# A change to a kernel

A Trainium2 kernel in Tile. Each change is traced through the code before it is run; then its result is given, and at the end why.

## The inputs

From the reference program:

~~~python
kernel_name = 'mk_seq_preln_d2_jaxref_r8_53b847'
~~~

The reference program's inputs, by name, type and shape:

~~~text
L0_attn_x: float32 [4, 1024, 128]
L0_attn_W_kv: float32 [128, 32]
L0_attn_g_kv: float32 [32]
L0_attn_W_kdec: float32 [32, 128]
L0_attn_W_vdec: float32 [32, 128]
L0_attn_W_q: float32 [128, 64]
L0_attn_W_qdec: float32 [64, 128]
L0_attn_W_krope: float32 [128, 512]
L0_attn_W_qrope: float32 [64, 512]
L0_attn_W_o: float32 [128, 128]
L0_ffn_router_w: float32 [128, 8]
L0_ffn_router_b: float32 [8]
L0_ffn_w1: float32 [8, 128, 1024]
L0_ffn_w2: float32 [8, 512, 128]
L1_attn_Wqkv: float32 [384, 128]
L1_attn_bqkv: float32 [384]
L1_attn_Wout: float32 [128, 128]
L1_attn_bout: float32 [128]
L1_attn_Wgate: float32 [128, 128]
L1_attn_bgate: float32 [128]
L1_attn_pos_bias: float32 [38, 16]
L1_ffn_ln_gamma: float32 [128]
L1_ffn_ln_beta: float32 [128]
L1_ffn_abel_w: float32 [128, 128]
L1_ffn_abel_b: float32 [128]
L1_ffn_moe_gate_w: float32 [128, 8]
L1_ffn_moe_gate_b: float32 [8]
L1_ffn_ew1: float32 [8, 128, 256]
L1_ffn_eb1: float32 [8, 256]
L1_ffn_ew2: float32 [8, 256, 128]
L1_ffn_eb2: float32 [8, 128]
L1_ffn_gens: float32 [3, 128, 128]
L1_ffn_gc_w: float32 [256, 1]
L1_ffn_gc_b: float32 [1]
~~~

## The kernel

This version passes the check below. Parts that the changes do not touch are left out, as marked.

~~~python
import itertools
from contextlib import ExitStack
import numpy as np
import concourse.bass as bass
import concourse.tile as tile
from concourse import bass_isa, mybir
from concourse.masks import make_identity
from concourse._compat import with_exitstack
F32 = mybir.dt.float32
BF16 = mybir.dt.bfloat16
I32 = mybir.dt.int32
AF = mybir.ActivationFunctionType
# ... lines 13 to 15 left out
P = 128
B, T, D = 4, 1024, 128
NB = T // P
NT = B * NB
H = 16
NPAIR = H // 2
ROPE, HD = 32, 8
# ... lines 23 to 40 left out
DIST = P - 1 + WIN
HSLOT = 32
# ... lines 43 to 46 left out
NROT = 3
# ... lines 48 to 51 left out
def shape_constants():
# ... lines 53 to 61 left out
    return {
# ... lines 63 to 73 left out
        "c_ninth": (
            np.arange(P)[:, None] % (2 * HSLOT) == np.array([HD, HSLOT + HD])
        ).astype(np.float32),
        "c_even": (
            np.arange(P)[:, None] // HSLOT % 2 == np.arange(2)
# ... lines 79 to 83 left out
def fused_layers(ctx: ExitStack, tc: tile.TileContext, a: dict, out: bass.AP):
    nc = tc.nc
    ctx.enter_context(nc.allow_non_contiguous_dma(reason="small per-partition vectors"))
    const = ctx.enter_context(tc.tile_pool(name="const", bufs=1))
    small = ctx.enter_context(tc.tile_pool(name="small", bufs=3))
    def load(name, shape, src, eng=None):
        t = const.tile(shape, F32, tag=name, name=name)
        (eng or nc.sync).dma_start(out=t, in_=src)
        return t
    def row_bcast(name, src, n):
        return load(name, [P, n], src.partition_broadcast(P), nc.gpsimd)
# ... lines 95 to 121 left out
    for b in range(1, B):
# ... lines 123 to 128 left out
    b_gate = load("b_gate", [P, 1], a["L1_attn_bgate"].rearrange("(p o) -> p o", o=1))
    w_out = load("w_out", [P, D], a["L1_attn_WoutT"])
# ... lines 131 to 145 left out
    def layer_norm(src):
        stats = small.tile([P, NB, 6], F32, tag="ln_stats")
        mv = small.tile([P, NB, 2], F32, tag="ln_mv")
        for i in range(NB):
            nc.vector.bn_stats(stats[:, i, :], src[:, i, :])
        for i in range(NB):
            nc.vector.bn_aggr(mv[:, i, :], stats[:, i, :])
        rstd = small.tile([P, NB], F32, tag="ln_rstd")
        nc.scalar.activation(rstd, mv[:, :, 1], AF.Sqrt, bias=ln_eps)
        nc.vector.reciprocal(rstd, rstd)
        return mv, rstd
    def normalize(dst, src, mv, rstd, i):
        nc.vector.tensor_scalar(
            dst, src, mv[:, i, 0:1], rstd[:, i : i + 1], ALU.subtract, ALU.mult
        )
    def first_max(oh, l, eq):
        mx = small.tile([P, NB], F32, tag="fm_mx")
# ... lines 163 to 168 left out
        rank = small.tile([P, NB], F32, tag="fm_rank")
# ... lines 170 to 195 left out
    def route(t0, t1, room, ps_1, slack=1):
# ... lines 197 to 217 left out
        xnas, xnT = [room([P, 4, D]) for _ in range(slack)], room([P, 512])
# ... lines 219 to 222 left out
        for b in range(t0 // NB, t1 // NB):
            til = slice(b * NB, (b + 1) * NB)
            own = slice(b * NB - t0, (b + 1) * NB - t0)
            xb = x[:, til, :]
            mv, rstd = layer_norm(xb)
            yield
            for g in range(NB // 4):
                xna = xnas[g % slack]
                for q in range(4):
                    i = g * 4 + q
                    (nc.vector, nc.gpsimd)[q % 2].tensor_scalar(
                        xna[:, q, :], xb[:, i, :], mv[:, i, 0:1], rstd[:, i : i + 1],
                        ALU.subtract, ALU.mult,
                    )
                for _ in range(slack):
# ... lines 238 to 241 left out
                nc.scalar.copy(xnT, ps)
# ... lines 243 to 248 left out
                for _ in range(slack):
                    yield
                ps = ps_1.tile([P, 512], F32, tag="ps1")
                for q in range(4):
                    nc.tensor.matmul(
                        ps[:, q * E : (q + 1) * E], xnT[:, q * P : (q + 1) * P], router_w,
# ... lines 255 to 263 left out
            nc.vector.tensor_tensor(
                lg, lg, mx.unsqueeze(2).to_broadcast([P, NB, E]), ALU.subtract
# ... lines 266 to 270 left out
            for _ in range(slack - 1):
                yield
        ps = ps_1.tile([P, 512], F32, tag="ps1")
# ... lines 274 to 280 left out
        before = room([P, E])
# ... lines 282 to 284 left out
        nc.vector.tensor_tensor(count, upto[:, :, nt - 1], before, ALU.subtract)
        nc.vector.tensor_tensor(uptof, uptof, total, ALU.subtract)
# ... lines 287 to 299 left out
        nc.vector.tensor_tensor(shift, ends, blocks, ALU.subtract)
        nc.vector.scalar_tensor_tensor(
            shift, shift, float(P), before, ALU.mult, ALU.subtract
# ... lines 303 to 341 left out
        for g in range(nt // 4):
# ... lines 343 to 347 left out
            for _ in range(slack):
                yield
        ps = ps_1.tile([P, 512], F32, tag="ps1")
        src = ps[:, : 2 * nblk]
        for t in range(nt):
            nc.tensor.matmul(
                src, inslot[:, t, :], idblk[:, t, :, :].rearrange("p j k -> p (j k)"),
# ... lines 355 to 357 left out
        nc.vector.tensor_copy(srcs, src.rearrange("p (j k) -> p j k", j=2))
# ... lines 359 to 364 left out
    keep = ph0.enter_context(tc.tile_pool(name="keep", bufs=1))
    with ExitStack() as ph:
        pc = ph.enter_context(tc.tile_pool(name="a_c", bufs=1))
        pk = ph.enter_context(tc.tile_pool(name="a_k", bufs=2))
        pw = ph.enter_context(tc.tile_pool(name="a_w", bufs=2))
        ps_v = ph.enter_context(tc.tile_pool(name="a_ps_v", bufs=1, space=PSUM))
        ps_1 = ph.enter_context(tc.tile_pool(name="a_ps_1", bufs=7, space=PSUM))
        ph.enter_context(tc.manual_schedule(engines={mybir.EngineType.PE}))
# ... lines 373 to 395 left out
        def heads_T(dst, nat, g, copy):
# ... lines 397 to 404 left out
            copy(dst[:, g * 4 : g * 4 + 4, :], ps.rearrange("p (q t) -> p q t", t=P))
        norms = {}
        def latents(n):
            b, c = divmod(n, 2)
            xb = x[:, b * NB : (b + 1) * NB, :]
            xns = []
            for q in range(4):
                xn = pw.tile([P, D], F32, tag="xn_nat", bufs=4)
                normalize(xn, xb[:, c * 4 + q, :], *norms[b], c * 4 + q)
                xns.append(xn)
            yield
            xnT = pw.tile([P, 512], F32, tag="xnT", bufs=1)
            ps = ps_1.tile([P, 512], F32, tag="ps1")
            for q in range(4):
                nc.tensor.transpose(ps[:, q * P : (q + 1) * P], xns[q], ident)
            nc.scalar.copy(xnT, ps)
            yield
            ps = ps_1.tile([P, 512], F32, tag="ps1")
            for q in range(4):
                nc.tensor.matmul(
                    ps[:, q * LAT : (q + 1) * LAT], xnT[:, q * P : (q + 1) * P], w_lat,
# ... lines 426 to 432 left out
            rms = small.tile([P, 4], F32, tag="rms")
            nc.vector.tensor_reduce(rms, sq, AX.X, ALU.add)
            nc.scalar.activation(rms, rms, AF.Sqrt, bias=rms_eps, scale=1.0 / KVR)
# ... lines 436 to 445 left out
            latent[n] = xnT, cT
            yield
        latent = {}
        def operands():
            norms[0] = layer_norm(x[:, :NB, :])
            coming = latents(0)
            next(coming)
            for _ in coming:
                yield
            for n in range(B * T // 512):
# ... lines 456 to 461 left out
                qT = (pk if n % 3 else keep).tile(
                    [P, NPAIR, 512], F32, tag="qT", bufs=2 if n % 3 else 1, name="qT"
                )
                xnT, cT = latent.pop(n)
                coming = latents(n + 1) if n + 1 < B * T // 512 else iter(())
                for q in range(4):
                    i = c * 4 + q
                    tok = slice(i * P, (i + 1) * P)
                    of = slice(q * P, (q + 1) * P)
                    if q == 2 and c == 1 and b + 1 < B:
                        norms[b + 1] = layer_norm(x[:, (b + 1) * NB : (b + 2) * NB, :])
                    if q == 3:
                        next(coming, None)
# ... lines 475 to 477 left out
                    nc.tensor.matmul(psk, xnT[:, of], w_krope, start=True, stop=True)
# ... lines 479 to 493 left out
                    ahead = q == 3 and n + 1 < B * T // 512
                    if ahead:
                        next(coming)
                        yield
                    for g in range(2):
                        heads_T(kT[:, :, tok], kn, g, nc.scalar.copy)
                        yield
                    if ahead:
                        next(coming)
                        yield
                    for g in range(2):
                        heads_T(qT[:, :, of], qn, g, (nc.vector.tensor_copy, nc.scalar.copy)[g])
                        if q == 3 and g == 1:
                            ready.append((b, c, kT, va, qT))
                        yield
                    if ahead:
                        next(coming)
                        yield
        def maxima(b, c, kT, va, qT):
            mxs = small.tile([P, 4, 2, H], F32, tag="mxs", bufs=2)
            def turn(m):
# ... lines 515 to 517 left out
                mT = small.tile([H, 512], F32, tag="mT", bufs=2)
                nc.scalar.copy(mT, ps[:H])
                for hh in range(2):
                    r = hh * SLOT + DQK
                    nc.sync.dma_start(
                        out=qT[r : r + 1, :, :], in_=mT[hh * NPAIR : (hh + 1) * NPAIR, :]
                    )
            def over():
                m = small.tile([P, 4, H], F32, tag="m", bufs=2)
# ... lines 527 to 533 left out
            for q in range(4):
                wide = (c * 4 + q + 1) * P
                for pr in range(NPAIR):
                    for k0 in range(0, wide, 512):
# ... lines 538 to 540 left out
                        for hh in range(2):
                            r0 = hh * SLOT
                            sc = ps_1.tile([P, 512], F32, tag="ps1")
                            nc.tensor.matmul(
                                sc[:, :n],
                                qT[r0 : r0 + SLOT, pr, q * P : (q + 1) * P],
# ... lines 547 to 567 left out
        def attend(b, c, kT, va, qT):
            on = pw.tile([P, 4, D], F32, tag="on", bufs=1)
            def normalized(avs, g):
# ... lines 571 to 576 left out
                rden = small.tile([P, 4, 4], F32, tag="rden")
# ... lines 578 to 608 left out
            for g in range(4):
                av = ps_v.tile([P, 512], F32, tag="av")
                for kb in order:
# ... lines 612 to 614 left out
                    def values(g=g, kb=kb, q0=q0, pts=pts, av=av):
                        for hl in range(4):
                            h = 4 * g + hl
                            nc.tensor.matmul(
                                av[hl * VSLOT : (hl + 1) * VSLOT, q0:],
                                va[:, kb, h * VW : h * VW + VSLOT],
                                pts[hl // 2][:, hl % 2, q0:],
# ... lines 622 to 628 left out
                    for pr in (2 * g, 2 * g + 1):
                        sts = []
                        for hh in range(2):
                            r0 = hh * SLOT
                            st = ps_1.tile([P, 512], F32, tag="ps1")
                            nc.tensor.matmul(
                                st[:, q0:],
                                kT[r0 : r0 + SLOT, pr, kb * P : (kb + 1) * P],
                                qT[r0 : r0 + SLOT, pr, q0:],
# ... lines 638 to 641 left out
                        for hh in range(2):
                            nc.scalar.activation(
                                pt[:, hh, q0:], sts[hh][:, q0:], AF.Exp, scale=ATT_SCALE
# ... lines 645 to 663 left out
        def exponential():
# ... lines 665 to 668 left out
            norm = small.tile([P, NROT], F32, tag="x_norm", bufs=1)
            nc.vector.tensor_reduce(norm, gens, AX.X, ALU.add, apply_absolute_value=True)
            nc.gpsimd.partition_all_reduce(norm, norm, P, bass_isa.ReduceOp.max)
            over = small.tile([P, NROT, EXPM_STEPS], F32, tag="x_over", bufs=1)
            for n in range(NROT):
                nc.vector.tensor_scalar(over[:, n, :], pow2, norm[:, n : n + 1], None, ALU.is_lt)
            over_i = small.tile([P, NROT, EXPM_STEPS], I32, tag="x_over_i", bufs=1)
            nc.vector.tensor_copy(over_i, over)
            nc.vector.tensor_scalar(over, over, -0.5, 1.0, ALU.mult, ALU.add)
            scale = small.tile([P, NROT], F32, tag="x_scale", bufs=1)
            nc.vector.tensor_reduce(scale, over, AX.X, ALU.mult)
            am, at, R, RT = [
                pw.tile([P, 2, 512], F32, tag="pt", bufs=4, name="pt")[:, 0, : NROT * P]
                .rearrange("p (n d) -> p n d", d=P) for _ in range(4)
            ]
            ident3 = ident.unsqueeze(1).to_broadcast(mat)
            nc.gpsimd.tensor_tensor(
                am, gens, scale.unsqueeze(2).to_broadcast(mat), ALU.mult
# ... lines 687 to 722 left out
        halves = B * T // 512
        chunks = 3 + 4 * 7
        items = (4 * NPAIR, 8 * NPAIR)
        making = operands()
        taking = (None for n in range(halves) for _ in maxima(*ready[n]))
        made = taken = 0
        def make(upto):
            nonlocal made
            while made < min(int(upto + 1e-6), halves * chunks):
                next(making)
                made += 1
        def take(upto):
            nonlocal taken
            while taken < min(int(upto + 1e-6), B * sum(items)):
                next(taking)
# ... lines 738 to 740 left out
        for k in range(first + items[0]):
# ... lines 742 to 747 left out
            if k % 2 == 0 or k > first + items[0] - 4:
                next(exping, None)
        for _ in exping:
# ... lines 751 to 756 left out
        routing = iter(())
        def start_routing():
            rooms = (
                pk.tile([P, NPAIR, 512], F32, tag="qT", bufs=2, name="qT"),
# ... lines 761 to 766 left out
        for n in range(halves):
# ... lines 768 to 782 left out
            for k, w in enumerate(weights):
# ... lines 784 to 786 left out
                following = next(steps)
# ... lines 788 to 790 left out
                next(routing, None)
# ... lines 792 to 798 left out
                if k == 1 and n == halves - 1:
                    w2 = keep.tile([P, E, NFC * D], F32, tag="qT", name="w2")
# ... lines 801 to 806 left out
        for _ in routing:
# ... lines 808 to 810 left out
    late = ctx.enter_context(
        tc.tile_pool(name="late", bufs=1, side="right", reuse_waits="tile")
# ... lines 813 to 819 left out
    with ph0 as ph:
        one = ph.enter_context(tc.tile_pool(name="f_1", bufs=1, reuse_waits="tile"))
        pw = ph.enter_context(tc.tile_pool(name="f_p", bufs=2, reuse_waits="tile"))
        ps_h = ph.enter_context(tc.tile_pool(name="f_ps_h", bufs=2, space=PSUM, reuse_waits="tile"))
        ps_t = ph.enter_context(tc.tile_pool(name="f_ps_t", bufs=1, space=PSUM, reuse_waits="tile"))
        ps_1 = ph.enter_context(tc.tile_pool(name="f_ps_1", bufs=2, space=PSUM, reuse_waits="tile"))
        ps_y = ph.enter_context(tc.tile_pool(name="f_ps_y", bufs=1, space=PSUM, reuse_waits="tile"))
        ph.enter_context(tc.manual_schedule(
            engines={mybir.EngineType.PE, mybir.EngineType.DVE, mybir.EngineType.Pool}
# ... lines 829 to 833 left out
        def fetch(j):
            (_, src_i, _, xn_d, _, _), k = of_group(j)
# ... lines 836 to 845 left out
        def front(j):
            (_, _, ex_i, _, _, _), k = of_group(j)
# ... lines 848 to 864 left out
        def back(j, hw, e):
            (_, _, _, _, y_d, _), k = of_group(j)
# ... lines 867 to 886 left out
        def tables():
# ... lines 888 to 893 left out
            for _ in range(3):
# ... lines 895 to 897 left out
            bias = one.tile([H, DIST], F32, tag="bias")
            nc.vector.tensor_copy(bias, ps[:H, :DIST])
            rev = one.tile([H, DIST], F32, tag="rev")
            nc.vector.tensor_copy(rev, bias[:, ::-1])
            bias_d = tc.dram_tile([2, H, DIST], F32, name="bias_d")
            nc.sync.dma_start(out=bias_d[0], in_=rev)
            nc.sync.dma_start(out=bias_d[1], in_=bias)
            yield
            w_qk = oc.tile([P, 2, H, HSLOT], F32, tag="w_qk")
# ... lines 907 to 914 left out
            for j in range(3):
                for hl in range(4)[slice(0, 4) if j == 0 else slice(j - 1, 4, 2)]:
                    nc.sync.dma_start(
                        out=b_qk[hl * HSLOT : hl * HSLOT + HD, j, :], in_=bq[min(j, 1), hl]
# ... lines 919 to 947 left out
            for dst, j in ((by_query, 1), (by_key, 0)):
                for h in range(H):
                    row = bias_d[j, h]
                    nc.sync.dma_start(
                        out=dst[:, h, :],
# ... lines 953 to 984 left out
                    x[:, t, :], yg[:, i, :], mp[:, t : t + 1], x[:, t, :], ALU.mult, ALU.add
                )
                if i % 2 == 1:
                    yield
        room = one.tile([P, 3584], F32, tag="room")
        aside = [route(*SORTED[1], Room(room), ps_1, slack=2), tables()]
        def piece():
            while aside:
                try:
                    next(aside[0])
                    return
                except StopIteration:
                    aside.pop(0)
        backs = {}
        first = routed[0][0]
        total = first + SORTED[1][1] - SORTED[1][0] + E - 1
        ahead = 5
        for j in range(ahead):
            fetch(j)
        turn(0)
        for j in range(total + 2):
            if j + ahead == first:
                while len(routed) < 2:
                    piece()
            if j + ahead < total:
                fetch(j + ahead)
            if j < total:
                backs[j] = back(j, *front(j))
            if j + 1 < total:
                turn(j + 1)
            piece()
            if j - 1 in backs:
                next(backs[j - 1])
            piece()
            if j - 2 in backs:
                next(backs.pop(j - 2))
            if j - 2 == first:
                for b in range(B - 2):
                    aside.append(outputs(b, pw.tile([P, NB, D], F32, tag="yg", name="yg")))
                aside.insert(-1, statistics())
# ... lines 1025 to 1031 stand in the diff
        xb = x[:, b * NB : (b + 1) * NB, :]
        def stats_of(src):
            stats = small.tile([P, NB, 6], F32, tag="ln_stats")
            mv = small.tile([P, NB, 2], F32, tag="ln_mv")
            for i in range(NB):
                nc.vector.bn_stats(stats[:, i, :], src[:, i, :])
                if i % 4 == 3:
                    yield
            for i in range(NB):
                nc.vector.bn_aggr(mv[:, i, :], stats[:, i, :])
            rstd = small.tile([P, NB], F32, tag="ln_rstd")
# ... lines 1043 to 1050 stand in the diff
            )
        mv, rstd = yield from stats_of(xb)
        for i in range(NB):
            normalized(xl[:, i, :], xb[:, i, :], mv, rstd, i)
        yield
        mv, rstd = yield from stats_of(xl)
        nc.gpsimd.tensor_tensor(xb, xb, xl, ALU.add)
        for g in range(NB // 4):
            xn = [xn_of() for q in range(4)]
            for q in range(4):
                normalized(xn[q], xl[:, g * 4 + q, :], mv, rstd, g * 4 + q)
            yield
            ps = ps_1.tile([P, 512], F32, tag="ps1")
            for q in range(4):
                nc.tensor.transpose(ps[:, q * P : (q + 1) * P], xn[q], ident)
            nc.vector.tensor_scalar(
                xnT[:, g * 512 : (g + 1) * 512], ps, gamma, beta, ALU.mult, ALU.add
            )
        yield
        ps = ps_1.tile([P, 512], F32, tag="ps1")
        for i in range(NB):
            nc.tensor.matmul(
                ps[:, i * E : (i + 1) * E], xnT[:, i * P : (i + 1) * P], mgate_w,
                start=True, stop=True,
            )
        lg = row()
        nc.vector.tensor_tensor(
            lg, ps[:, : NB * E].rearrange("p (i e) -> p i e", e=E),
            mgate_b.unsqueeze(1).to_broadcast([P, NB, E]), ALU.add,
        )
        yield
        oh1 = row()
        m1 = first_max(oh1, lg, row())
        yield
        nc.vector.scalar_tensor_tensor(lg, oh1, -3e38, lg, ALU.mult, ALU.add)
        oh2 = row()
        m2 = first_max(oh2, lg, row())
        e2 = small.tile([P, NB], F32, tag="e2")
        nc.vector.tensor_tensor(e2, m2, m1, ALU.subtract)
        nc.scalar.activation(e2, e2, AF.Exp)
        yield
        p1 = small.tile([P, NB], F32, tag="p1")
        nc.vector.tensor_scalar(p1, e2, 1.0, None, ALU.add)
        nc.vector.reciprocal(p1, p1)
        nc.vector.tensor_tensor(e2, e2, p1, ALU.mult)
        wt = row()
        nc.vector.tensor_tensor(
            wt, oh1, p1.unsqueeze(2).to_broadcast([P, NB, E]), ALU.mult
        )
        nc.vector.tensor_tensor(
            oh2, oh2, e2.unsqueeze(2).to_broadcast([P, NB, E]), ALU.mult
        )
        nc.vector.tensor_tensor(wt, wt, oh2, ALU.add)
        yield
        wTs = []
        for c in range(T // 512):
            ps = ps_1.tile([P, 512], F32, tag="ps1")
            for q in range(4):
                nc.tensor.transpose(
                    ps[:E, q * P : (q + 1) * P], wt[:, c * 4 + q, :], ident
                )
            wT = wT_of()
            nc.scalar.copy(wT, ps[:E])
            w_d = tc.dram_tile([E, 512], F32, name=f"wt_d{b}{c}")
            nc.sync.dma_start(out=w_d[:, :], in_=wT)
            wTs.append(w_d)
            yield
        prepared[b] = xnT, wTs
    with ph1 as ph:
        pk = ph.enter_context(tc.tile_pool(name="o_k", bufs=2, reuse_waits="tile"))
        pw = ph.enter_context(tc.tile_pool(name="o_p", bufs=2, reuse_waits="tile"))
        ps_v = ph.enter_context(tc.tile_pool(name="o_ps_v", bufs=1, space=PSUM, reuse_waits="tile"))
        ps_s = ph.enter_context(tc.tile_pool(name="o_ps_s", bufs=2, space=PSUM, reuse_waits="tile"))
        ps_1 = ph.enter_context(tc.tile_pool(name="o_ps_1", bufs=3, space=PSUM, reuse_waits="tile"))
        av = ps_v.tile([P, 512], F32, tag="av")
        zero = pw.tile([P, P], F32, tag="zero", bufs=1)
        nc.gpsimd.memset(zero, 0.0)
        due = []
        def later(steps, do):
            due.append([steps, do])
        def pass_step():
            for item in list(due):
                item[0] -= 1
# ... lines 1134 to 1142 stand in the diff
            va = pk.tile([P, NB, VCOLS], F32, tag="va")
            on = pk.tile([P, NB, D], F32, tag="on")
            of[b] = xnT, gT, va, on
            nc.gpsimd.memset(va, 1.0)
            q_d = tc.dram_tile([T, D], F32, name=f"q_d{b}")
            k_d = tc.dram_tile([REACH + T, D], F32, name=f"k_d{b}")
            v_d = tc.dram_tile([REACH + T, D], F32, name=f"v_d{b}")
            rows[b] = q_d, k_d, v_d
            for d in (k_d, v_d):
                for r in range(0, REACH, P):
                    n = min(P, REACH - r)
# ... lines 1154 to 1167 stand in the diff
            nc.gpsimd.tensor_tensor(
                xb, xb, b_out.unsqueeze(1).to_broadcast([P, NB, D]), ALU.add
            )
            def of_tokens(c, j):
                ps = ps_1.tile([P, 512], F32, tag="ps1")
                for q in range(4):
                    nc.tensor.matmul(
                        ps[:, q * D : (q + 1) * D],
                        xnT[:, c * 512 + q * P : c * 512 + (q + 1) * P],
                        w_qkv[:, j * D : (j + 1) * D], start=True, stop=True,
                    )
                return ps.rearrange("p (q d) -> p q d", q=4)
            def store(d, c, tile):
                r = d.shape[0] - T + c * 512
                nc.sync.dma_start(
                    out=d[r : r + 512, :].rearrange("(q p) d -> p q d", p=P), in_=tile
                )
            for c in range(T // 512):
                for j in range(2):
                    ps = of_tokens(c, j)
                    stage = pw.tile([P, 4, D], F32, tag="stage")
                    bias = b_qkv[:, j * D : (j + 1) * D].unsqueeze(1).to_broadcast([P, 4, D])
                    if j == 0:
                        nc.vector.scalar_tensor_tensor(
                            stage, ps, L1_SCALE, bias, ALU.mult, ALU.add
                        )
                    else:
                        nc.vector.tensor_tensor(stage, ps, bias, ALU.add)
                    store((q_d, k_d)[j], c, stage)
                    yield
            for c in range(T // 512):
# ... lines 1199 to 1205 stand in the diff
                    "p q (h d) -> p q h d", d=VW
                )[:, :, :, :HD]
                nc.vector.tensor_tensor(
                    vac, ps.rearrange("p q (h d) -> p q h d", d=HD),
                    b_qkv[:, 2 * D :].rearrange("p (h d) -> p h d", d=HD).unsqueeze(1)
                    .to_broadcast([P, 4, H, HD]), ALU.add,
                )
                stage = pw.tile([P, 4, D], F32, tag="stage")
                nc.scalar.copy(stage.rearrange("p q (h d) -> p q h d", d=HD), vac)
                store(v_d, c, stage)
                yield
        def chunk_of_operands(n, c):
            b, g = units[n]
            xnT = of[b][0]
            qT, kT = made[n]
            tok = slice(c * 512, (c + 1) * 512)
            for j in range(2):
                ps = ps_1.tile([P, 512], F32, tag="ps1")
                nc.tensor.matmul(
                    ps, w_qk[:, j, 4 * g : 4 * g + 4, :].rearrange("p h s -> p (h s)"),
                    xnT[:, tok], start=True, stop=True,
                )
                if j == 0:
                    nc.scalar.activation(
                        qT[:, tok], ps, AF.Identity, bias=b_qk[:, 0, g : g + 1],
                        scale=L1_SCALE,
                    )
                else:
                    for pl in range(2):
                        nc.scalar.activation(
                            kT[:, pl, tok], ps, AF.Identity,
                            bias=b_qk[:, 1 + pl, g : g + 1], scale=even[:, pl : pl + 1],
                        )
# ... lines 1239 to 1245 stand in the diff
                pk.tile([P, T], F32, tag="qT", bufs=3, name="qT"),
                pk.tile([P, 2, T], F32, tag="kT", bufs=3, name="kT"),
# ... lines 1248 to 1256 stand in the diff
            shape = [P, NB, NFAR, 4]
            def __init__(self, n):
                self.b, self.g = units[n]
            def rows_of(self, d, tag):
                t = pw.tile([P, NB * NFAR, 4 * HD], F32, tag=tag, bufs=1, name=tag)
                for o, off in enumerate(FAR):
                    nc.sync.dma_start(
                        out=t.rearrange("p (i o) d -> p i o d", o=NFAR)[:, :, o, :],
                        in_=d[REACH - off : REACH - off + T, self.g * 32 : (self.g + 1) * 32]
                        .rearrange("(i p) d -> p i d", p=P),
                    )
                return t
            def load_keys(self):
                self.k = self.rows_of(rows[self.b][1], "far_k")
                self.q = pw.tile([P, NB, 4 * HD], F32, tag="far_q", bufs=1, name="far_q")
                nc.sync.dma_start(
                    out=self.q,
                    in_=rows[self.b][0][:, self.g * 32 : (self.g + 1) * 32].rearrange(
                        "(i p) d -> p i d", p=P
                    ),
                )
            def load_values(self):
                self.v = self.rows_of(rows[self.b][2], "far_v")
            def scores(self):
                prod = pw.tile([P, NB * NFAR, 4 * HD], F32, tag="far_prod", bufs=1, name="prod")
                nc.gpsimd.tensor_tensor(
                    prod.rearrange("p (i o) d -> p i o d", o=NFAR),
                    self.k.rearrange("p (i o) d -> p i o d", o=NFAR),
                    self.q.unsqueeze(2).to_broadcast([P, NB, NFAR, 4 * HD]), ALU.mult,
                )
                part = prod.rearrange("p r (h d) -> p r h d", d=HD)
                for n in (4, 2):
                    nc.gpsimd.tensor_tensor(
                        part[:, :, :, :n], part[:, :, :, :n], part[:, :, :, n : 2 * n], ALU.add
                    )
                self.s = pw.tile([P, NB * NFAR, 4], F32, tag="far_s", name="far_s")
                nc.gpsimd.tensor_tensor(self.s, part[:, :, :, 0], part[:, :, :, 1], ALU.add)
                nc.gpsimd.tensor_tensor(
                    self.s, self.s,
# ... lines 1296 to 1298 left out
            def maxima(self):
                self.m = small.tile([P, NB, 4], F32, tag="far_m", name="far_m")
# ... lines 1301 to 1303 left out
            def subtract(self, mxs):
                s = self.s.rearrange("p (i o) h -> p i o h", o=NFAR)
                nc.gpsimd.tensor_tensor(
                    s, s, mxs.rearrange("p l i -> p i l").unsqueeze(2).to_broadcast(self.shape),
                    ALU.subtract,
# ... lines 1309 to 1322 left out
                ):
                    t = pw.tile([P, NB, w], F32, tag=tag, name=tag)
                    nc.gpsimd.tensor_tensor(
                        part[:, :, :2], part[:, :, :2], part[:, :, 2:4], ALU.add
                    )
                    nc.gpsimd.tensor_tensor(t, part[:, :, 0], part[:, :, 1], ALU.add)
                    nc.gpsimd.tensor_tensor(t, t, part[:, :, 4], ALU.add)
                    self.sums.append(t)
        fars = {}
        maxs_of = {}
        def maxima(n):
            b, g = units[n]
            qT, kT = made[n]
            mxs = pw.tile([P, 4, NB], F32, tag="mxs")
            maxs_of[n] = mxs
            for i in range(NB):
                k0 = max(0, i * P - MAXO)
                w = (i + 1) * P - k0
                sc = ps_s.tile([P, 2, 512], F32, tag="st", name="sc")
                for pl in range(2):
                    for hh in range(2):
                        r0 = hh * 2 * HSLOT
                        nc.tensor.matmul(
                            sc[:, hh, pl * 256 : pl * 256 + w],
                            qT[r0 : r0 + 2 * HSLOT, i * P : (i + 1) * P],
                            kT[r0 : r0 + 2 * HSLOT, pl, k0 : k0 + w], start=True, stop=True,
                        )
                sm = pw.tile([P, 4, WIN], F32, tag="sm", bufs=1)
                nc.vector.tensor_tensor(
                    sm[:, :, :w], sc.rearrange("p h (l c) -> p (h l) c", l=2)[:, :, :w],
                    by_query[:, 4 * g : 4 * g + 4, :w][:, :, ::-1], ALU.add,
                )
                nc.vector.tensor_reduce(mxs[:, :, i], sm[:, :, :w], AX.X, ALU.max)
                yield
            def over():
                near = mxs.rearrange("p l i -> p i l")
                nc.vector.tensor_tensor(near, near, fars[n].m, ALU.max)
                later(1, turn)
            def turn():
                ps = ps_1.tile([P, 512], F32, tag="ps1")
                nc.tensor.transpose(ps[: 4 * NB, :P], mxs.rearrange("p l i -> p (l i)"), ident)
                mT = pw.tile([4 * NB, P], F32, tag="mT")
                nc.scalar.activation(mT, ps[: 4 * NB, :P], AF.Copy, scale=-1.0)
                for hl in range(4):
                    r = hl * HSLOT + HD
                    nc.sync.dma_start(
                        out=qT[r : r + 1, :].rearrange("o (i t) -> o i t", t=P),
                        in_=mT[hl * NB : (hl + 1) * NB, :],
                    )
            later(1, over)
        def attend(n):
            b, g = units[n]
            qT, kT = made.pop(n)
            gT, va, on = of[b][1:]
            avs = {}
            def normalized(c):
                ps = ps_1.tile([P, 512], F32, tag="ps1")
                for q in range(4):
                    nc.tensor.transpose(
                        ps[:, q * P : (q + 1) * P], avs[c][:, q * P : (q + 1) * P], ident
                    )
                pv = ps.rearrange("p (q h s) -> p q h s", q=4, s=VSLOT)
                fv, fs = fars[n].sums
                rden = small.tile([P, 4, 4], F32, tag="rden")
                nc.vector.tensor_tensor(
                    rden, pv[:, :, :, HD], fs[:, c * 4 : c * 4 + 4, :], ALU.add
                )
                nc.vector.reciprocal(rden, rden)
                own = on[:, c * 4 : c * 4 + 4, g * 32 : (g + 1) * 32].rearrange(
                    "p q (h d) -> p q h d", d=HD
                )
                nc.vector.tensor_tensor(
                    own, pv[:, :, :, :HD],
                    fv[:, c * 4 : c * 4 + 4, :].rearrange("p q (h d) -> p q h d", d=HD), ALU.add,
                )
                nc.vector.tensor_tensor(
                    own, own, rden.unsqueeze(3).to_broadcast([P, 4, 4, HD]), ALU.mult
                )
                if g == 3:
                    later(1, lambda: turned(c))
            def turned(c):
                ps = ps_1.tile([P, 512], F32, tag="ps1")
                for q in range(4):
                    nc.tensor.transpose(
# ... lines 1407 to 1413 stand in the diff
                for q in range(4):
                    o = po[:, q * D : (q + 1) * D]
                    nc.tensor.matmul(
                        o, acc[:, q * P : (q + 1) * P], w_out, start=True, stop=True
                    )
                xt = x[:, b * NB + c * 4 : b * NB + c * 4 + 4, :]
                nc.vector.tensor_tensor(
                    xt, xt, po.rearrange("p (q d) -> p q d", d=D), ALU.add
                )
            for kb in range(NB):
                q0 = kb * P
                w = min(WIN, T - q0)
                st = ps_s.tile([P, 2, 512], F32, tag="st")
                for pl in range(2):
                    for hh in range(2):
                        r0 = hh * 2 * HSLOT
                        nc.tensor.matmul(
                            st[:, hh, pl * 256 : pl * 256 + w],
                            kT[r0 : r0 + 2 * HSLOT, pl, q0 : q0 + P],
                            qT[r0 : r0 + 2 * HSLOT, q0 : q0 + w],
                            start=True, stop=True,
                        )
                sb = pw.tile([P, 4, WIN], F32, tag="sb")
                nc.vector.tensor_tensor(
                    sb[:, :, :w], st.rearrange("p h (l c) -> p (h l) c", l=2)[:, :, :w],
                    by_key[:, 4 * g : 4 * g + 4, WIN - w :][:, :, ::-1], ALU.add,
                )
                pt = pw.tile([P, 4, WIN], F32, tag="pt")
                nc.scalar.activation(pt[:, :, :w], sb[:, :, :w], AF.Exp)
                def values(kb=kb, q0=q0, w=w, pt=pt):
                    cut = min(w, 512 - q0 % 512)
                    for lo, hi in ((0, cut), (cut, w)):
                        if lo == hi:
                            continue
                        for hl in range(4):
                            hv = (4 * g + hl) * VW
                            c0 = (q0 + lo) % 512
                            nc.tensor.matmul(
                                av[hl * VSLOT : (hl + 1) * VSLOT, c0 : c0 + hi - lo],
                                va[:, kb, hv : hv + VSLOT],
                                pt[:, hl, lo:hi],
                                start=(kb == 0), stop=(kb == NB - 1),
                                skip_group_check=True,
                            )
                    c, q = divmod(kb, 4)
                    if q == 0:
                        avs[c] = pw.tile([P, 512], F32, tag="avs", name="avs")
                    cols = slice(q * P, (q + 1) * P)
                    nc.scalar.copy(avs[c][:, cols], av[:, cols])
                    if c == 0:
                        nc.scalar.copy(av[:, cols], zero)
                    if q == 3:
                        later(2, lambda: normalized(c))
                yield values
# ... lines 1468 to 1474 stand in the diff
            next(making)
        maxs = (None for n in range(len(units)) for _ in maxima(n))
        spare = pk.tile([P, NB, D], F32, tag="on", name="on")
        last = itertools.chain(*[outputs(b, spare) for b in range(B - 2, B)])
        fars[0] = Far(0)
        for k in range(NB + lead):
# ... lines 1481 to 1490 stand in the diff
                fars[1].load_keys()
            if k == NB:
                fars[0].maxima()
            if k == NB + 1:
                fars[0].subtract(maxs_of.pop(0))
                fars[1].scores()
            if k == NB + 2:
                fars[0].values()
            pass_step()
        waiting = []
        preparing = None
        def prepare_first():
            yield from prepare(
                0, ps_1, first_xnT,
                pk.tile([P, T], F32, tag="gT", name="gT").rearrange("p (i d) -> p i d", d=D),
                lambda: pw.tile([P, D], F32, tag="xn_nat", bufs=4, name="xn_nat"),
                lambda: pw.tile([P, 512], F32, tag="acc", name="acc")[:E],
# ... lines 1508 to 1513 stand in the diff
            if n + 3 == len(units):
                preparing = prepare_first()
            attending = attend(n)
            for s in range(NB):
                next(maxs, None)
# ... lines 1519 to 1526 stand in the diff
                    for _ in making:
                        pass
                if n + 1 < len(units):
                    if s == 3:
                        fars[n + 1].maxima()
                        fars[n + 1].load_values()
                    if s == 6:
                        fars[n + 1].subtract(maxs_of.pop(n + 1))
                if n + 2 < len(units):
                    if s == 3:
                        fars[n + 2] = Far(n + 2)
                        fars[n + 2].load_keys()
                    if s == 6:
                        fars[n + 2].scores()
                if n + 1 < len(units) and s == 7:
                    fars[n + 1].values()
                pass_step()
                waiting = following
            fars.pop(n - 1, None)
        for values in waiting:
            values()
        while due:
            pass_step()
        for _ in preparing:
            pass
    with ExitStack() as ph:
        one = ph.enter_context(tc.tile_pool(name="m_1", bufs=1, reuse_waits="tile"))
        pw = ph.enter_context(tc.tile_pool(name="m_p", bufs=2, reuse_waits="tile"))
        ps_h = ph.enter_context(tc.tile_pool(name="m_ps_h", bufs=4, space=PSUM, reuse_waits="tile"))
        ps_y = ph.enter_context(tc.tile_pool(name="m_ps_y", bufs=2, space=PSUM, reuse_waits="tile"))
        ps_1 = ph.enter_context(tc.tile_pool(name="m_ps_1", bufs=2, space=PSUM, reuse_waits="tile"))
        ph.enter_context(tc.manual_schedule(engines={mybir.EngineType.PE}))
        NF = FF1 // P
        steps = E * NF
        nchunk = B * T // 512
        wbs, wTs, hds, abs_, mTs = {}, {}, {}, {}, {}
        ones = one.tile([P, P], F32, tag="ones")
        nc.gpsimd.memset(ones, 1.0)
        abel_b = one.tile([P, 4, D], F32, tag="abel_b")
# ... lines 1566 to 1573 left out
        def prepare_next(b):
            yield from prepare(
                b, ps_1, pw.tile([P, T], F32, tag="xnT", name="xnT"),
                pw.tile([P, NB, D], F32, tag="xl", bufs=1, name="xl"),
                lambda: pw.tile([P, D], F32, tag="xn", bufs=8, name="xn"),
                lambda: pw.tile([E, 512], F32, tag="wT", name="wT"),
                pw.tile([P, 6, NB, E], F32, tag="narrow", bufs=1, name="narrow"),
# ... lines 1581 to 1591 left out
        def hidden(n):
# ... lines 1593 to 1601 left out
            nc.scalar.activation(hd, ps, AF.Gelu, bias=eb1[:, e, f : f + 1])
# ... lines 1603 to 1621 left out
        def mixed(k):
# ... lines 1623 to 1642 left out
            nc.vector.tensor_tensor(mix, moe, ab, ALU.subtract)
            yield
            gate = small.tile([P, 4], F32, tag="gate")
# ... lines 1646 to 1652 left out
            nc.scalar.activation(gate, gate, AF.Sigmoid, bias=gc_b)
# ... lines 1654 to 1664 left out
        def piece():
            while aside:
                try:
                    next(aside[0])
# ... lines 1669 to 1675 left out
        for n in range(nchunk * steps):
            k, s = divmod(n, steps)
            b, c = divmod(k, T // 512)
            if s == 0:
# ... lines 1680 to 1682 left out
                if c == 0 and b + 1 < B:
# ... lines 1684 to 1691 left out
            if s == 0:
                mTs[k] = mT = ps_y.tile([P, 512], F32, tag="mT", name="mT")
                nc.tensor.matmul(mT, eb2, wTs[k], start=True, stop=False)
# ... lines 1695 to 1702 left out
def kernel(**inputs):
# ... lines 1704 to 1719 left out
    out = nc.dram_tensor("out_0", (B, T, D), F32, kind="ExternalOutput").ap()
# ... lines 1721 to 1724 left out
~~~

## The check

Each version is built for the chip and then run in the instruction-level simulator with its race detector on. The run must end, and the outputs must be finite and agree with the reference within bounds. A version can fail by a data race, a semaphore race, a deadlock, NaN or inf, wrong values, a read of memory that it has not written, or a refusal by the build. The simulator fills memory that was never written with NaN and refuses most reads of bytes that still belong to an earlier tile. Tile gives a tile its slot at its first write; tiles of one tag take their slots in the order in which the code first writes them, while other ready work may be reordered; a deadlock over slots is found when the kernel is built.

## Change 1, to the kernel above

~~~diff
--- before.py
+++ after.py
@@ -1025,7 +1025,7 @@
         while aside:
             piece()
     prepared = {}
-    def prepare(b, ps_1, xnT, xl, xn_of, wT_of, narrow):
+    def prepare(b, ps_1, xnT, xl, xn_of, wT_of, narrow, by_scalar=False):
         rows = iter(range(6))
         def row():
             return narrow[:, next(rows)]
@@ -1043,8 +1043,17 @@
             nc.scalar.activation(rstd, mv[:, :, 1], AF.Sqrt, bias=ln_eps)
             yield
             nc.vector.reciprocal(rstd, rstd)
+            if by_scalar:
+                nc.vector.scalar_tensor_tensor(
+                    mv[:, :, 0], mv[:, :, 0], -1.0, rstd, ALU.mult, ALU.mult
+                )
             return mv, rstd
         def normalized(dst, src, mv, rstd, i):
+            if by_scalar:
+                nc.scalar.activation(
+                    dst, src, AF.Identity, bias=mv[:, i, 0:1], scale=rstd[:, i : i + 1]
+                )
+                return
             eng = (nc.vector, nc.gpsimd)[i % 2]
             eng.tensor_scalar(
                 dst, src, mv[:, i, 0:1], rstd[:, i : i + 1], ALU.subtract, ALU.mult
@@ -1134,9 +1143,13 @@
                 if item[0] <= 0:
                     due.remove(item)
                     item[1]()
+        half_b = small.tile([P, 1], F32, tag="half_b", name="half_b")
+        nc.gpsimd.tensor_scalar(half_b, b_gate, 0.5, None, ALU.mult)
+        nc.gpsimd.tensor_scalar(w_out, w_out, 0.5, None, ALU.mult)
         of = {}
         made = {}
         rows = {}
+        sharers = {}
         def shared(b):
             xnT = pk.tile([P, T], F32, tag="xnT")
             gT = pk.tile([P, T], F32, tag="gT")
@@ -1154,14 +1167,19 @@
                     nc.sync.dma_start(out=d[r : r + n, :], in_=zero[:n])
             xb = x[:, b * NB : (b + 1) * NB, :]
             mv, rstd = layer_norm(xb) if b > 0 else first_norm
+            nmr = small.tile([P, NB], F32, tag="nmr", name="nmr")
+            nc.vector.scalar_tensor_tensor(nmr, mv[:, :, 0], -1.0, rstd, ALU.mult, ALU.mult)
             for c in range(T // 512):
+                xns = [pw.tile([P, D], F32, tag="xn_nat", bufs=4, name="xn_nat") for q in range(4)]
+                for q, xn in enumerate(xns):
+                    i = c * 4 + q
+                    nc.scalar.activation(
+                        xn, xb[:, i, :], AF.Identity, bias=nmr[:, i : i + 1],
+                        scale=rstd[:, i : i + 1],
+                    )
+                yield
                 ps = ps_1.tile([P, 512], F32, tag="ps1")
-                for q in range(4):
-                    xn = pw.tile([P, D], F32, tag="xn_nat", bufs=4)
-                    nc.vector.tensor_scalar(
-                        xn, xb[:, c * 4 + q, :], mv[:, c * 4 + q, 0:1],
-                        rstd[:, c * 4 + q : c * 4 + q + 1], ALU.subtract, ALU.mult,
-                    )
+                for q, xn in enumerate(xns):
                     nc.tensor.transpose(ps[:, q * P : (q + 1) * P], xn, ident)
                 nc.scalar.copy(xnT[:, c * 512 : (c + 1) * 512], ps)
                 yield
@@ -1199,7 +1217,7 @@
                 tok = slice(c * 512, (c + 1) * 512)
                 ps = ps_1.tile([P, 512], F32, tag="ps1")
                 nc.tensor.matmul(ps, w_gate, xnT[:, tok], start=True, stop=True)
-                nc.scalar.activation(gT[:, tok], ps, AF.Sigmoid, bias=b_gate)
+                nc.scalar.activation(gT[:, tok], ps, AF.Tanh, bias=half_b, scale=0.5)
                 yield
                 ps = of_tokens(c, 2)
                 vac = va[:, c * 4 : c * 4 + 4, : H * VW].rearrange(
@@ -1239,7 +1257,9 @@
                 yield
         def operands(n):
             b, g = units[n]
-            sharing = shared(b) if g == 0 else iter(())
+            if g == 0 and b not in sharers:
+                sharers[b] = shared(b)
+            sharing = sharers[b] if g == 0 else iter(())
             if n > 0:
                 yield from sharing
             made[n] = (
@@ -1248,9 +1268,10 @@
             )
             for c in range(T // 512):
                 if n == 0:
-                    next(sharing)
-                    if c > 0:
-                        yield
+                    for _ in range(2 if c == 0 else 6):
+                        next(sharing)
+                        if c > 0:
+                            yield
                 yield from chunk_of_operands(n, c)
             yield from sharing
         class Far:
@@ -1407,7 +1428,9 @@
                         ps[:, q * P : (q + 1) * P], on[:, c * 4 + q, :], ident
                     )
                 acc = pw.tile([P, 512], F32, tag="acc")
-                nc.vector.tensor_tensor(acc, ps, gT[:, c * 512 : (c + 1) * 512], ALU.mult)
+                nc.vector.scalar_tensor_tensor(
+                    acc, gT[:, c * 512 : (c + 1) * 512], 1.0, ps, ALU.add, ALU.mult
+                )
                 later(1, lambda: projected(c, acc))
             def projected(c, acc):
                 po = ps_1.tile([P, 512], F32, tag="ps1")
@@ -1468,7 +1491,10 @@
         units = [(b, g) for b in range(B) for g in range(4)]
         lead = 3
         ph.enter_context(tc.manual_schedule(
-            engines={mybir.EngineType.PE, mybir.EngineType.DVE, mybir.EngineType.Pool}
+            engines={
+                mybir.EngineType.PE, mybir.EngineType.DVE, mybir.EngineType.Pool,
+                mybir.EngineType.SP,
+            }
         ))
         making = itertools.chain(operands(0), operands(1))
         for _ in range(3):
@@ -1481,10 +1507,11 @@
             next(maxs)
             for _ in range(2):
                 next(making, None)
+            if k == 2:
+                fars[0].load_keys()
             if k == 3:
-                fars[0].load_keys()
-            if k == 4:
                 fars[0].scores()
+            if k == 5:
                 fars[0].load_values()
             if k == 7:
                 fars[1] = Far(1)
@@ -1508,6 +1535,7 @@
                 pk.tile([P, NB, D], F32, tag="on", name="on").rearrange(
                     "p i d -> p (i d)"
                 )[:, : 6 * NB * E].rearrange("p (r i e) -> p r i e", r=6, e=E),
+                by_scalar=True,
             )
         for n in range(len(units)):
             making = operands(n + 2) if n + 2 < len(units) else preparing
@@ -1519,8 +1547,15 @@
                 following = [next(attending)]
                 for values in waiting:
                     values()
-                for _ in range(1 if n + 2 < len(units) and units[n + 2][1] else 3):
-                    next(making, None)
+                for _ in range(2 if n + 2 < len(units) and not units[n + 2][1] else 1):
+                    if next(making, making) is making and n + 2 < len(units):
+                        b, g = units[n + 2]
+                        if g > 1 and b + 1 < B:
+                            if b + 1 not in sharers:
+                                sharers[b + 1] = shared(b + 1)
+                            next(sharers[b + 1], None)
+                        elif preparing is not None:
+                            next(preparing, None)
                 if n > 0:
                     next(last, None)
                 if s == NB - lead - 1 and n + 2 < len(units):
~~~

### Trace

1. Hunks in diff order.
- `prepare` gains `by_scalar`. `mv[:, :, 0]` becomes −mean·rstd, and `normalized` becomes a ScalarE Identity with [P,1] bias and scale.
- New `half_b` in `small`, `w_out` halved in place on Pool, and a new dict `sharers`.
- `shared`: new `nmr` [P,8]. Four `xn_nat` tiles (bufs=4) are written by ScalarE, then a yield, then the transposes into `ps1`.
- Gate: Sigmoid becomes Tanh with `scale=0.5`.
- `operands` takes `shared` from `sharers`. Unit 0 pulls 2 steps, then 6.
- `turned`: `acc` = (gT + 1)·ps.
- SP joins the manual schedule.
- Startup: `load_keys` moves to k=2, `scores` to k=3, `load_values` to k=5.
- The first `prepare` uses `by_scalar=True`. The main loop uses a new pacing, with `shared(b + 1)` and `preparing` started early.

2. Normalization algebra. ScalarE computes func(scale·in + bias), so rstd·x + (−mean·rstd) equals (x − mean)·rstd. In `prepare`, `mv` is read only by `normalized`, and both `stats_of` calls apply the sign. `nmr` and `rstd` are [P,8], and their slices are [P,1] fp32 in SBUF, which is legal on ScalarE. The in-place write of `mv[:, :, 0]` has identical input and output patterns. `shared` leaves `mv` alone and writes `nmr`, so `first_norm` keeps its value.

3. Gate algebra. sigmoid(z) = 0.5·(1 + tanh(z/2)) with z = ps + b_gate. `bias=half_b, scale=0.5` gives z/2. `acc` is (1 + tanh)·ps, and the missing 0.5 sits in `w_out`. Is the output bias halved too? It is added separately by `nc.gpsimd.tensor_tensor(xb, xb, b_out...)`, so it is not. `w_out` is scaled once, outside `shared`, and its printed matmul is in `projected`. The new VectorE instruction has one PSUM input (`ps`) and one SBUF input, so the rule of at most one PSUM tensor input holds. The Pool operands are all SBUF.

4. Yields in `shared`. Normalization gives 4 (xns0, xnT0, xns1, xnT1), the q/k stores give 4, and gate/v for two chunks gives 4: 12 in all. `chunk_of_operands` yields twice.
`operands(0)`: two pulls end after xnT0, then Y1 and Y2 are chunk 0. Six pulls follow: Y3 xns1, Y4 xnT1, Y5 q0, Y6 k0, Y7 q1, Y8 k1. Y9 and Y10 are chunk 1; Y11 gate0, Y12 v0, Y13 gate1, Y14 v1. `operands(1)` gives Y15 to Y18.

5. Does startup read an operand early? Three pulls come first, then two per k after `next(maxs)`. `maxima(0)` at i=4 needs token 512, which is chunk 1. Before k=4 there were 3+8=11 pulls, so Y10 is done. At k=8 `maxima(1)` starts after 19 pulls, so `made[1]` and both its chunks exist.

6. Far loads. At k=2 there have been 9 pulls, and Y8 stored the last k rows, so `load_keys` reads complete `q_d` and `k_d`; the lead rows were zero-filled at the first pull. `scores` at k=3 follows. At k=5 there have been 15 pulls, and Y14 stored v1, so `load_values` is covered. At k=4 it would have had 13 and missed v1; the move accounts for that. `fars[1].load_keys` at k=7 reuses the single `far_k` after the scores of k=3.

7. Early sharing: is a `pk` slot (bufs=2) requested while still held? `shared(b+1)` can start at n=4b. There `operands(4b+2)` gives its 4 yields at s=0..3, and s=4 finds it exhausted. Unit 4b−1's last `values` run at s=0 and queue `later(2, ...)`. `normalized(1)` runs at s=1, `turned(1)` at s=2, `projected` at s=3. So the previous `va` is free after s=0, `on` and `gT` after s=2. The new `va` memset comes at s=4, behind all of these. `xnT` of b−1 was last read while unit 4b−1's operands were made, at n=4b−3.

8. Progress. n=4b gives 4 sharing steps (s=4..7) and n=4b+1 gives 4 more, 8 in all: q and k rows stored. At n=4b+2 two pulls per s finish the other 4 by s=1. Chunks come at s=2 and s=3, so `made[n+2]` exists before `maxs` reaches that unit at s=5. `Far(n+2).load_keys` at s=3 finds its rows. v rows are complete before the next unit's `load_values`. `kT`/`qT` have three slots for units n, n+1 and n+2; unit n−1's last score matmul is earlier in PE order than the new write.

9. Is x ready for the earlier `shared(2)`? `last` writes x for batches 2 and 3, one step per s from n=1. `shared(2)` now starts at n=4, s=4, after 28 steps of `last`. The printed loop yields on odd i, four per batch; the earlier part of `outputs` is left out. Batch 2 comes first in the chain, so 28 steps leave wide room. `shared(1)` at n=0 uses a batch whose outputs were drained by `while aside: piece()`. `spare` shares tag `on`, but the new `on` tiles are first written in `normalized`, whose timing did not move.

10. `xn_nat`: the four tiles now live across a yield. Could a second user take a slot in between? Only one `shared` runs at a time, and chunk 1's tiles follow chunk 0's transposes. `prepare_first` starts pulling at n=13, s=4, long after `shared(3)` ended at n=10. Its `xl` takes a `gT` slot: batch 2's was last read at n=12, s=2. `narrow` takes the `on` slot of batch 2, likewise free. `wT_of` uses `acc`, read soon after being written.

11. Preparing. It has 16 yields. n=13 gives 4 pulls (units[15] has b+1=4, so the `elif` runs), and n=14 and n=15 give 8 each. The final `for _ in preparing` drains the rest. At n≥14 `n + 2 < len(units)` guards `units[n + 2]`. The rebound `b, g` shadow nothing printed: the closures have their own.

12. SP in program order: could it block on something later? Each SP DMA reads a stage, `mT`, `zero`, `wT` or DRAM rows produced earlier in the text, and its slots are freed by earlier text (`far_v` by `values` at s=7 before the load at s=3; `far_k` by `scores` at s=6). PE, DVE and Pool keep text order too, so no cycle closes. DRAM write-to-read order comes from tracked dependencies with completion waits, not from the queue.

13. Space: `half_b` and `nmr` add about 192 bytes per partition with three slots each. The total cannot be formed from printed lines.

14. Weighing. No fault is found. The riskiest new access is the early `va` memset of `shared(b+1)`, closed by the 4 yields that hold it back to s=4, behind `turned` at s=2. Residual risks are the unseen length of `outputs`, the space total, and SP as a manual engine. The forecast is that the version should pass.

Verdict before the run: it passes the check (chance of passing: 83 in 100).

### Result

The version passed the check. It also gave the right result on a Trainium2 chip.

## Why change 1 passed

A near version produced NaN or inf:

~~~text
NonfiniteError: v_d0_11434 has 31232 nan elements, 95.3125%
~~~

From that version to this one:

~~~diff
--- before.py
+++ after.py
@@ -1385,7 +1385,10 @@
                 mT = pw.tile([4 * NB, P], F32, tag="mT")
                 nc.scalar.activation(mT, ps[: 4 * NB, :P], AF.Copy, scale=-1.0)
-                nc.sync.dma_start(
-                    out=qT[HD::HSLOT, :].rearrange("l (i t) -> l i t", t=P), in_=mT.rearrange("(l i) t -> l i t", l=4),
-                )
+                for hl in range(4):
+                    r = hl * HSLOT + HD
+                    nc.sync.dma_start(
+                        out=qT[r : r + 1, :].rearrange("o (i t) -> o i t", t=P),
+                        in_=mT[hl * NB : (hl + 1) * NB, :],
+                    )
             later(1, over)
         def attend(n):
@@ -1509,4 +1512,5 @@
             if k == 3:
                 fars[0].scores()
+            if k == 5:
                 fars[0].load_values()
             if k == 7:
~~~

The startup load of the far values could most easily have broken. `shared` gained `yield` after the `xn_nat` activations, and `operands(0)` now pulls `2 if c == 0 else 6` steps. The two `store(v_d, c, stage)` calls therefore run in pulls 12 and 14 of `making`. Three pulls precede the loop and two more precede the tests in each k. The old place, k == 4, has 13 pulls and misses the second store. `if k == 5:` has 15, so both stores precede `load_values` in the text.

The near version left `fars[0].load_values()` under `if k == 3:`, after 11 pulls, when neither value store had been issued. Its message fits: one T by 32 read of `v_d0` is 32768 elements. The 1536 that are not NaN are 48 rows of 32, likely the zero-filled lead rows for an offset of 48. The other 976 rows are unwritten tokens.

The rule comes from the code and the check: a read placed before its write has no write to wait for, and unwritten memory is NaN. The strided `mT` store also differs, but the message names `v_d0`, which that store does not touch; its own effect was not run alone.

The trace in hindsight. The forecast was right. Step 6 decided it: 9 pulls for `load_keys`, 15 for `load_values`, 13 too few. Recounting steps 4 and 5 gives the same 14 and 18 yields. Step 11 is false at "The final `for _ in preparing` drains the rest": 4 + 8 + 8 pulls make 20 against 16 yields, so nothing is left. Step 14 names the `va` memset as riskiest; the near run points to the load that step 6 had closed. Step 9 rested on the left-out part of `outputs`, and step 13 on a total that could not be formed. The pass settles both for the checker, and SP under `manual_schedule` too; the right result on the chip is a separate finding.

To carry over. When a change adds a yield to a generator or moves a load between fixed pull counts, recount the pulls up to the last store of the rows that the load reads. In unrolled code like this, Tile by itself orders a read only behind a write that is traced before it.
